# Row maxima of the first 18 query tiles from paired key chunks, with negated keys, seven PSUM banks and preset maxima

A Trainium2 kernel in raw Bass, reviewed for correctness before it was run.

## The reference

~~~python
import numpy as np
import jax
import jax.numpy as jnp
def _softmax(x, axis=-1):
    return jax.nn.softmax(x, axis=axis)
def _gelu(x):
    return jax.nn.gelu(x, approximate=True)
def _silu(x):
    return jax.nn.silu(x)
def _sigmoid(x):
    return jax.nn.sigmoid(x)
def _layernorm(x, axis=-1, eps=1e-05):
    m = jnp.mean(x, axis=axis, keepdims=True)
    v = jnp.var(x, axis=axis, keepdims=True)
    return (x - m) / jnp.sqrt(v + eps)
def _scatter_add(tgt, idx, src, axis=0):
    return tgt.at[idx].add(src)
def _segment_sum(src, seg, n):
    return jax.ops.segment_sum(src, seg, n)
kernel_name = 'mk_prb_d1_jaxref_r4_5739b7'
def setup_inputs(seed: int=0):
    np.random.seed(seed)
    _w = jnp.asarray
    def _L0_attn_setup():
        import jax, jax.numpy as jnp
        import numpy as np
        NUM_HEADS = 16
        key = jax.random.key(seed)
        k1, k2, k3 = jax.random.split(key, 3)
        B, D, N = (2, 512, 256)
        x = jax.random.normal(k1, (B, D, N), dtype=jnp.float32)
        W_qkv = jax.random.normal(k2, (N, 3 * N), dtype=jnp.float32) * (1.0 / np.sqrt(N))
        b_qkv = jax.random.normal(k3, (3 * N,), dtype=jnp.float32) * 0.01
        return {'x': x, 'W_qkv': W_qkv, 'b_qkv': b_qkv}
    _L0_attn_in = _L0_attn_setup()
    def _L0_ffn_setup():
        import jax, jax.numpy as jnp
        import numpy as np
        D_MODEL = 256
        EXPANSION = 4
        D_HIDDEN = D_MODEL * EXPANSION
        NUM_STAGES = int(np.log2(D_HIDDEN))
        def butterfly(y, weights, dim):
            lead = y.shape[:-1]
            for stage in range(weights.shape[0]):
                s = 2 ** stage
                nb = dim // (2 * s)
                yr = y.reshape(*lead, nb, 2, s)
                a = yr[..., 0, :]
                b = yr[..., 1, :]
                w = weights[stage].reshape(nb, s, 2, 2)
                na = w[..., 0, 0] * a + w[..., 0, 1] * b
                nb2 = w[..., 1, 0] * a + w[..., 1, 1] * b
                y = jnp.stack([na, nb2], axis=-2).reshape(*lead, dim)
            return y
        key = jax.random.key(seed)
        ks = jax.random.split(key, 6)
        B, S = (4, 512)
        x = jax.random.normal(ks[0], (B, S, D_MODEL), jnp.float32)
        W_exp = jax.random.normal(ks[1], (D_MODEL, D_HIDDEN), jnp.float32) * 0.02
        b_exp = jnp.zeros((D_HIDDEN,), jnp.float32)
        up_weights = jax.random.normal(ks[2], (NUM_STAGES, D_HIDDEN // 2, 2, 2), jnp.float32) * 0.02
        up_bias = jnp.zeros((D_HIDDEN,), jnp.float32)
        down_weights = jax.random.normal(ks[3], (NUM_STAGES, D_HIDDEN // 2, 2, 2), jnp.float32) * 0.02
        W_con = jax.random.normal(ks[4], (D_HIDDEN, D_MODEL), jnp.float32) * 0.02
        b_con = jnp.zeros((D_MODEL,), jnp.float32)
        down_bias = jnp.zeros((D_MODEL,), jnp.float32)
        return dict(x=x, W_exp=W_exp, b_exp=b_exp, up_weights=up_weights, up_bias=up_bias, down_weights=down_weights, W_con=W_con, b_con=b_con, down_bias=down_bias)
    _L0_ffn_in = _L0_ffn_setup()
    _d = {'L0_attn_x': _L0_attn_in['x'], 'L0_attn_W_qkv': _L0_attn_in['W_qkv'], 'L0_attn_b_qkv': _L0_attn_in['b_qkv'], 'L0_ffn_W_exp': _L0_ffn_in['W_exp'], 'L0_ffn_b_exp': _L0_ffn_in['b_exp'], 'L0_ffn_up_weights': _L0_ffn_in['up_weights'], 'L0_ffn_up_bias': _L0_ffn_in['up_bias'], 'L0_ffn_down_weights': _L0_ffn_in['down_weights'], 'L0_ffn_W_con': _L0_ffn_in['W_con'], 'L0_ffn_b_con': _L0_ffn_in['b_con'], 'L0_ffn_down_bias': _L0_ffn_in['down_bias']}
    _x0 = _d['L0_attn_x']
    _d['L0_attn_x'] = jax.random.normal(jax.random.fold_in(jax.random.key(seed), 1), (2, 4096, 256), dtype=_x0.dtype)
    del _x0
    return _d
def reference(L0_attn_x, L0_attn_W_qkv, L0_attn_b_qkv, L0_ffn_W_exp, L0_ffn_b_exp, L0_ffn_up_weights, L0_ffn_up_bias, L0_ffn_down_weights, L0_ffn_W_con, L0_ffn_b_con, L0_ffn_down_bias):
    def _L0_attn_ref(x, W_qkv, b_qkv):
        import jax, jax.numpy as jnp
        import numpy as np
        NUM_HEADS = 16
        B, D, N = x.shape
        H = NUM_HEADS
        p = N // H
        qkv = (x @ W_qkv + b_qkv).reshape(B, D, 3, H, p).transpose(2, 0, 3, 1, 4)
        q, k, v = (qkv[0], qkv[1], qkv[2])
        scores = jax.nn.softmax(jnp.einsum('bhip,bhjp->bhij', q, k), axis=-1)
        out = jnp.einsum('bhij,bhjp->bhip', scores, v)
        return out.reshape(B, D, N)
    def _L0_ffn_ref(x, W_exp, b_exp, up_weights, up_bias, down_weights, W_con, b_con, down_bias):
        import jax, jax.numpy as jnp
        import numpy as np
        D_MODEL = 256
        EXPANSION = 4
        D_HIDDEN = D_MODEL * EXPANSION
        NUM_STAGES = int(np.log2(D_HIDDEN))
        def butterfly(y, weights, dim):
            lead = y.shape[:-1]
            for stage in range(weights.shape[0]):
                s = 2 ** stage
                nb = dim // (2 * s)
                yr = y.reshape(*lead, nb, 2, s)
                a = yr[..., 0, :]
                b = yr[..., 1, :]
                w = weights[stage].reshape(nb, s, 2, 2)
                na = w[..., 0, 0] * a + w[..., 0, 1] * b
                nb2 = w[..., 1, 0] * a + w[..., 1, 1] * b
                y = jnp.stack([na, nb2], axis=-2).reshape(*lead, dim)
            return y
        h = jnp.einsum('bsd,dh->bsh', x, W_exp) + b_exp
        h = butterfly(h, up_weights, D_HIDDEN)
        h = jax.nn.gelu(h + up_bias, approximate=False)
        h = butterfly(h, down_weights, D_HIDDEN)
        y = jnp.einsum('bsh,hd->bsd', h, W_con) + b_con
        return y + down_bias
    x = L0_attn_x
    xn = _layernorm(x, axis=-1)
    x = x + _L0_attn_ref(xn, L0_attn_W_qkv, L0_attn_b_qkv) + _L0_ffn_ref(xn, L0_ffn_W_exp, L0_ffn_b_exp, L0_ffn_up_weights, L0_ffn_up_bias, L0_ffn_down_weights, L0_ffn_W_con, L0_ffn_b_con, L0_ffn_down_bias)
    return x
_drawn_inputs = setup_inputs
def setup_inputs(seed=0):
    import zlib
    import numpy as np
    out = dict(_drawn_inputs(seed))
    spreads = {'L0_ffn_b_exp': (0.0, 0.1),
     'L0_ffn_up_bias': (0.0, 0.1),
     'L0_ffn_b_con': (0.0, 0.1),
     'L0_ffn_down_bias': (0.0, 0.1)}
    factors = {'L0_attn_b_qkv': 4.322}
    for name, (base, spread) in spreads.items():
        noise = np.random.default_rng([zlib.crc32(name.encode()), seed]).standard_normal(out[name].shape)
        drawn = base * np.exp(spread * noise) if base else spread * noise
        out[name] = jnp.asarray(drawn.astype(out[name].dtype))
    for name, factor in factors.items():
        out[name] = (out[name] * factor).astype(out[name].dtype)
    return out
~~~

## The kernel before

This version passed the check below.

Parts that the change does not touch are left out, as marked.

~~~python
from contextlib import ExitStack
from itertools import accumulate
import concourse.bass as bass
from concourse import mybir
F32 = mybir.dt.float32
BF16 = mybir.dt.bfloat16
F32R = mybir.dt.float32r
ALU = mybir.AluOpType
ACT = mybir.ActivationFunctionType
AX_X = mybir.AxisListType.X
P = 128
BANK = 512
EPS = 1e-5
HEADS = 16
class Chain:
    def __init__(self, engine, sem, done=0):
        self.engine, self.sem, self.done = engine, sem, done
    def __call__(self, instruction):
        self.done = self.done + 1
        instruction.then_inc(self.sem, 1)
        self.engine.wait_ge(self.sem, self.done)
def attention_and_butterfly_ffn(nc, x, w_qkv, b_qk_columns, b_v, w_exp, b_exp, up_planes, up_bias_columns, down_planes,
                                w_con_t, b_con, down_bias, out):
    B, N, D = x.shape
    HD = D // HEADS
    KD = D // P
    TILES = B * N // P
    CT = BANK // P
    CHUNKS = TILES // CT
    HID = w_exp.shape[1]
    HT = HID // P
    STAGES = up_planes.shape[0]
    PAIRS = HID // 2
    QB = 2048
    SUPER = B * N * HEADS // QB
    QG = QB // BANK
    QT = QB // P
    KT = N // P
    PARTS = 2
    ROWS = 3 * HD
    VW = 32
    MAX_PARTS = 2
    HALF_N = N // 2
    HALF_P = P // 2
    UNITS = KT // 2
    EXPS = QG * KT
    PIECES = N // BANK
    TILES_ALL = SUPER * QT
    UNITS_ALL = SUPER * UNITS
    TURN_TILE = 2
    AHEAD = QT + 5
    COLUMNS = PIECES - 1
    WEIGHT_OPS = 36
    LOWEST = -3.4e38
    q_dram = nc.dram_tensor("q_parts", [PARTS, B * D, N], F32, kind="Internal").ap()
    k_dram = nc.dram_tensor("k_parts", [PARTS, B * D, N], F32, kind="Internal").ap()
    diff_dram = nc.dram_tensor("k_difference_parts", [PARTS, B * D, BANK], F32, kind="Internal").ap()
    v_dram = nc.dram_tensor("v_columns", [B * HEADS, P, KT, HD], F32, kind="Internal").ap()
    xnt_dram = nc.dram_tensor("xn_transposed", [P, KD, B * N], F32, kind="Internal").ap()
    x_tiles = x.rearrange("b (t p) d -> p (b t) d", p=P)
    out_tiles = out.rearrange("b (t p) d -> p (b t) d", p=P)
    with ExitStack() as ctx:
        before_ffn = ctx.enter_context(ExitStack())
        def sb(name, shape, dt=F32, until=ctx):
            return until.enter_context(nc.sbuf_tensor(name, shape, dt))
        def sem(name):
            return ctx.enter_context(nc.semaphore(name))
        psum = ctx.enter_context(nc.psum_tensor("psum", [P, 8, BANK], F32))
        y = sb("y", [P, TILES, D])
        ident = sb("ident", [P, P])
        ident_bf = sb("ident_bf", [P, P], BF16)
        one = sb("one", [1, 2])
        warm = sb("warm", [1, 2])
        w_up = sb("w_up", [P, 3, HID])
        w_down_t = sb("w_down_t", [P, KD, HID])
        planes = sb("planes", [P, 2, 4, PAIRS], until=before_ffn)
        fold = sb("fold", [P, 3, PAIRS], until=before_ffn)
        q_rows = [sb("q_rows0", [P, QB], F32R, until=before_ffn)]
        k_rows = [sb("k_rows0", [P, HALF_N], F32R, until=before_ffn)]
        k_diff = [sb("k_diff0", [P, BANK], F32R, until=before_ffn)]
        prepare = ctx.enter_context(ExitStack())
        def row(vector, n=P):
            return vector.rearrange("(a d) -> a d", a=1).to_broadcast([n, vector.shape[0]])
        wqkv = sb("wqkv", [P, KD, 3 * D], until=prepare)
        bqk = sb("bqk", [P, 2 * KD], until=prepare)
# ... lines 86 to 101 left out
        LOADS, K_LOADS = 4, 6
        def load_q(sp, head, half, slot):
            rows = bass.ds(HD * head, HD)
            for lower in (0, HALF_P):
                for first, part, copies in ((0, 0, 2), (2, 1, 1)):
                    src = q_dram[part:part + 1, rows, QB * half:QB * half + QB].to_broadcast([copies, HD, QB])
                    dst = q_rows[slot][lower + HD * first:lower + HD * (first + copies), :].bitcast(F32)
                    sp.dma_start(dst, src).then_inc(s_q[slot], 16)
        def load_k(sp, head, slot):
            rows = bass.ds(HD * head, HD)
            for half in range(2):
                for first, count in ((0, 2), (2, 1)):
                    src = k_dram[0:count, rows, HALF_N * half:HALF_N * half + HALF_N]
                    lower = HALF_P * half + HD * first
                    sp.dma_start(k_rows[slot][lower:lower + HD * count, :].bitcast(F32), src).then_inc(s_k[slot], 16)
            for first, count in ((0, 2), (2, 1)):
                lower = HALF_P + HD * first
                sp.dma_start(k_diff[slot][lower:lower + HD * count, :].bitcast(F32), diff_dram[0:count, rows, :])\
                  .then_inc(s_k[slot], 16)
        ps_xt, ps_qk, ps_v = psum[:, 0:2, :], psum[:, 2:6, :], psum[:, 6:8, :]
        s_w = sem("weights_loaded")
# ... lines 123 to 144 left out
        def from_chunk(m):
            return ps_qk[:, m, :].rearrange("p (k t) -> p k t", t=QT) if m < KD else ps_qk[:, m, :]
        def in_chunk_order(m, dst):
            return dst.rearrange("p (t k) -> p k t", t=QT) if m < KD else dst
        def chunk_loop(step):
            for c in range(CHUNKS):
                step(c, c // 2, c % 2, min(c, 2), CHUNKS - c)
        IN_ROW = CHUNKS // B
        DIFF_FROM, DIFF_TO = IN_ROW - 2, IN_ROW - 1
        with nc.Block() as block:
            @block.gpsimd
            def _(pool):
# ... lines 157 to 165 left out
                pool.wait_ge(s_w, 16 * 5)
                nc.gpsimd.tensor_tensor(btail[:, 0, :], btail[:, 0, :], btail[:, 1, :], ALU.add).then_inc(s_res, 1)
                pool.wait_ge(s_res, 1)
                tail_bias = btail[:, 0, :].unsqueeze(1).to_broadcast([P, CT, D])
                with pool.Fori(0, CHUNKS) as c:
                    pool.wait_ge(s_xn, CT * c + CT)
                    tiles = y[:, bass.ds(CT * c, CT), :]
                    nc.gpsimd.tensor_tensor(tiles, tiles, tail_bias, ALU.add).then_inc(s_res, 1)
            @block.sync
            def _(sp):
# ... lines 176 to 182 left out
                for c in range(2, 4):
                    sp.wait_ge(s_moments, 2 * CT * (c - 1))
                    sp.dma_start(y[:, CT * c:CT * c + CT, :], x_tiles[:, CT * c:CT * c + CT, :]).then_inc(s_x[c % 2], 16)
                def step(c, i, p, before, left):
                    if left == 4:
                        for m in range(2 * KD):
# ... lines 189 to 197 left out
                    sp.wait_ge(s_xt, KD * c + KD)
                    sp.dma_start(xnt_dram[:, :, bass.ds(BANK * c, BANK)], xnt[:, KD * p:KD * p + KD, :]).then_inc(s_xt_out[p], 16)
                    for m in range(2 * KD):
                        sp.wait_ge(s_parts, 2 * KD * c + m + 1)
# ... lines 202 to 212 left out
                    dst = v_dram[bass.ds(HEADS * b, HEADS), :, bass.ds(CT * of_row, CT), :].rearrange("h p t d -> p h (t d)")
                    sp.dma_start(dst, v_sb[:, HEADS * p:HEADS * p + HEADS, :]).then_inc(s_v_out[p], 16)
                chunk_loop(step)
            @block.scalar
            def _(act):
                def deviation(c, p):
                    act.wait_ge(s_moments, 2 * CT * c + 2 * CT)
                    nc.scalar.activation(std[:, p, :], mv[:, CT * p:CT * p + CT, 1], ACT.Sqrt, bias=eps[:, :]).then_inc(s_std, 1)
                act.wait_ge(s_ident, 6)
                nc.scalar.activation(warm[0:1, 0:1], one[0:1, 0:1], ACT.Sqrt)
                deviation(0, 0)
                deviation(1, 1)
                act.wait_ge(s_xt_ps, 1)
                for k in range(KD):
                    nc.scalar.copy(xnt[:, k, :], ps_xt[:, k, :]).then_inc(s_xt, 1)
                act.wait_ge(s_w, 16 * 5)
                def step(c, i, p, before, left):
                    def copy_next(q):
                        act.wait_ge(s_xt_ps, c + 2)
                        if before:
                            act.wait_ge(s_xt_out[q], 16 * (i + p))
                            act.wait_ge(s_v_ps, 2 * c)
                        for k in range(KD):
                            nc.scalar.copy(xnt[:, KD * q + k, :], ps_xt[:, k, :]).then_inc(s_xt, 1)
                    for m in range(2 * KD):
                        if m == KD and left > 1:
                            copy_next(1 - p)
                        act.wait_ge(s_qk_ps, 2 * KD * c + m + 1)
                        if before:
                            act.wait_ge(s_parts_out[m], 16 * c)
                        nc.scalar.activation(in_chunk_order(m, parts[:, PARTS * m, :]), from_chunk(m),
                                             ACT.Identity, bias=bqk[:, m:m + 1]).then_inc(s_high, 1)
# ... lines 245 to 247 left out
                    if of_row == DIFF_TO:
                        for k in range(KD):
                            act.wait_ge(s_diff, KD * b + k + 1)
                            if b > 0:
                                act.wait_ge(s_diff_out, 16 * KD * b)
                            nc.scalar.copy(diff_parts[:, PARTS * k, :], k_kept[:, k, :]).then_inc(s_diff_high, 1)
                chunk_loop(step)
            @block.vector
            def _(dve):
# ... lines 257 to 282 left out
                def low_part(c, m):
                    dve.wait_ge(s_high, 2 * KD * c + m + 1)
                    high = in_chunk_order(m, parts[:, PARTS * m, :].bitcast(F32))
                    nc.vector.scalar_tensor_tensor(in_chunk_order(m, parts[:, PARTS * m + 1, :]), from_chunk(m),
                                                   bqk[:, m:m + 1], high, ALU.add, ALU.subtract).then_inc(s_parts, 1)
                def step(c, i, p, before, left):
                    if left > 2:
                        moments(c + 2, i + 1, p)
# ... lines 291 to 320 left out
            def _(pe):
                def transposes(c, p, first=False):
                    pe.wait_ge(s_xn, CT * c + CT)
                    if not first:
                        pe.wait_ge(s_xt, KD * c)
                    for k in range(KD):
                        for t in range(CT):
                            last = nc.tensor.transpose(ps_xt[:, k, P * t:P * t + P],
                                                       xn[:, CT * p + t, P * k:P * k + P], ident[:, :])
                    last.then_inc(s_xt_ps, 1)
                pe.wait_ge(s_ident, 6)
                transposes(0, 0, first=True)
                pe.wait_ge(s_w, 16 * 5)
                def step(c, i, p, before, left):
                    pe.wait_ge(s_xt, KD * c + KD)
                    if before:
                        pe.wait_ge(s_parts, 2 * KD * c)
                    for m in range(2 * KD):
                        if m == KD and left > 1:
                            transposes(c + 1, 1 - p)
                        for k in range(KD):
                            last = nc.tensor.matmul(ps_qk[:, m, :], wqkv[:, k, P * m:P * m + P],
                                                    xnt[:, KD * p + k, :], start=(k == 0), stop=(k == KD - 1))
                        last.then_inc(s_qk_ps, 1)
                    if before:
                        pe.wait_ge(s_v, 2 * c)
                    for t in range(CT):
                        for k in range(KD):
                            last = nc.tensor.matmul(ps_v[:, t // 2, (t % 2) * D:(t % 2) * D + D],
                                                    xnt[:, KD * p + k, P * t:P * t + P],
                                                    wqkv[:, k, 2 * D:3 * D], start=(k == 0), stop=(k == KD - 1))
                        if t % 2:
                            last.then_inc(s_v_ps, 1)
                chunk_loop(step)
        prepare.close()
        probs = sb("probs", [P, 4, QG * BANK], until=before_ffn)
        v_cols = sb("v_cols", [P, 2 * KT, VW], until=before_ffn)
        q_rows += [sb(f"q_rows{n}", [P, QB], F32R, until=before_ffn) for n in range(1, 4)]
        k_rows += [sb("k_rows1", [P, HALF_N], F32R, until=before_ffn)]
        k_diff += [sb("k_diff1", [P, BANK], F32R, until=before_ffn)]
        o_t = sb("o_t", [P, QT, VW], until=before_ffn)
        maxima = sb("maxima", [P, 2, QT * COLUMNS], until=before_ffn)
        neg_max = sb("neg_max", [P, QT], until=before_ffn)
        neg_parts = sb("neg_parts", [P, MAX_PARTS * QT], BF16, until=before_ffn)
        neg_rows = sb("neg_rows", [MAX_PARTS * QT, P], F32R, until=before_ffn)
        recip = sb("recip", [P, QT], until=before_ffn)
        spill = sb("spill", [P, 2, BANK], until=before_ffn)
        merged = sb("merged", [P, BANK], BF16, until=before_ffn)
        ps_s = psum[:, 0:4, :]
        ps_max = psum[:, 4:7, :]
        ps_o = psum[:, 7, :]
        PIECE = [(1, 0), (1, 1), (0, 0), (1, 2), (0, 1), (0, 2), (1, 3), (0, 3)]
        DIFFERENCE, MERGED = 3, 6
        SCORE = [(r // 2 % 2, 2 * (r // 4) + r % 2) for r in range(2 * QG)]
        LAST_OF_HALF = [max(r for r in range(2 * QG) if SCORE[r][0] == h) for h in range(2)]
        use_of, by_vector, by_scalar = {}, [], []
        def use(what, vector):
            use_of[what] = len(by_vector)
            by_vector.append(int(vector))
            by_scalar.append(int(not vector))
        use((0, DIFFERENCE), False)
        for n in range(TILES_ALL + TURN_TILE + 1):
            if n % QT == TURN_TILE and n > QT:
                use(("neg", n // QT - 1), True)
            for j in range(PIECES if n < TILES_ALL else 0):
                if j != DIFFERENCE:
                    use((n, j), True)
                elif n + 1 < TILES_ALL:
                    use((n + 1, j), False)
        vector_uses, scalar_uses = list(accumulate(by_vector)), list(accumulate(by_scalar))
        def region(n):
            return ps_max[:, n % 3, :]
        s_ones = sem("k_ones_made")
        s_ones_in = sem("k_ones_in_place")
        s_vc = [sem(f"v_cols_loaded{n}") for n in range(2)]
        s_set = sem("constants_set")
        s_region = sem("region_multiplied")
        s_region_free = sem("region_reduced")
        s_diff_ps = sem("difference_multiplied")
        s_spilled = sem("difference_rectified")
        s_fin = sem("maxima_finished")
        s_neg_in = sem("neg_rows_in_place")
        s_score = sem("scores_multiplied")
        s_exp = sem("exps_done")
        s_pv = sem("probs_used")
        s_o_free = sem("sums_transposed")
        s_recip = sem("sums_inverted")
        s_evac = sem("sums_added")
        s_plane = [sem(f"planes_loaded{n}") for n in range(2)]
        s_wld = sem("ffn_weights_loaded")
        s_fold = sem("pool_chain")
        FIN = 3
        def wait_for_stores(engine):
            for m in range(2 * KD):
                engine.wait_ge(s_parts_out[m], 16 * CHUNKS)
            for p in range(2):
                engine.wait_ge(s_v_out[p], 16 * CHUNKS // 2)
                engine.wait_ge(s_xt_out[p], 16 * CHUNKS // 2)
        with nc.Block() as block:
            @block.gpsimd
            def _(pool):
                wait_for_stores(pool)
                nc.gpsimd.memset(probs[0:MAX_PARTS, 0, :], 1.0).then_inc(s_ones, 1)
                ones = Chain(pool, s_set)
                ones(nc.gpsimd.memset(v_cols[:, :, HD:HD + 1], 1.0))
# ... lines 426 to 470 left out
                def scale_and_add(s):
# ... lines 472 to 474 left out
                    dst = y[:, s:s + 1, :].rearrange("p o (t d) -> p (o t) d", d=HD)
                    nc.gpsimd.tensor_tensor(dst, dst, dims, ALU.add).then_inc(s_evac, 1)
                load_planes(0)
                for s in range(SUPER):
# ... lines 479 to 483 left out
            def _(sp):
                def load_v(n, slot):
                    src = v_dram[bass.ds(n, 1), :, :, :].rearrange("o p t d -> (o p) t d")
                    sp.dma_start(v_cols[:, KT * slot:KT * slot + KT, 0:HD], src).then_inc(s_vc[slot], 16)
                def place_neg(m):
                    sp.wait_ge(s_region_free, vector_uses[use_of["neg", m]])
                    for lower in (0, HALF_P):
                        dst = q_rows[m % 4][lower + ROWS:lower + ROWS + MAX_PARTS, :].bitcast(F32)
                        sp.dma_start(dst, neg_rows[:, :].bitcast(F32)).then_inc(s_neg_in, 16)
                wait_for_stores(sp)
                load_q(sp, 0, 1, 1)
                sp.wait_ge(s_ones, 1)
                for slot in range(2):
                    for lower in (0, HALF_P):
                        dst = k_rows[slot][lower + ROWS:lower + ROWS + MAX_PARTS, :].bitcast(F32)
                        sp.dma_start(dst, probs[0:MAX_PARTS, 0, :]).then_inc(s_ones_in, 16)
                sp.wait_ge(s_set, 2)
                load_v(0, 0)
                place_neg(0)
                for s in range(SUPER):
# ... lines 504 to 506 left out
                    if more:
                        load_q(sp, head, s % 2, (s + 2) % 4)
                    if more and s % 2 == 0:
                        load_k(sp, head, head % 2)
                        if s > 0:
                            sp.wait_ge(s_pv, KT * s)
                        load_v(head, head % 2)
                    if s + 1 < SUPER:
                        place_neg(s + 1)
                sp.wait_ge(s_neg_in, 2 * 16 * SUPER)
                sp.wait_ge(s_ones_in, 16 * 4)
                for n in range(4):
                    sp.wait_ge(s_q[n], 16 * LOADS * SUPER // 4)
                for n in range(2):
                    sp.wait_ge(s_k[n], 16 * K_LOADS * SUPER // 4)
                    sp.wait_ge(s_vc[n], 16 * SUPER // 4)
            @block.scalar
            def _(act):
                def exp(u, r):
                    half, g = SCORE[r]
                    if g == 0 and u >= 2:
                        act.wait_ge(s_pv, 2 * (u - 2) + half + 1)
                    act.wait_ge(s_score, 2 * QG * u + r + 1)
                    nc.scalar.activation(probs[:, 2 * (u % 2) + half, BANK * g:BANK * g + BANK],
                                         ps_s[:, r % 4, :], ACT.Exp).then_inc(s_exp, 1)
                def rectify(n):
                    act.wait_ge(s_diff_ps, n + 1)
                    if n >= 2:
                        act.wait_ge(s_region_free, vector_uses[use_of[n - 2, MERGED]])
                    nc.scalar.activation(spill[:, n % 2, :], region(use_of[n, DIFFERENCE]), ACT.Relu).then_inc(s_spilled, 1)
                for n in range(AHEAD):
                    rectify(n)
                act.wait_ge(s_ones_in, 16 * 4)
                for r in range(QG):
                    exp(0, r)
                rectify(AHEAD)
                for r in range(QG, 2 * QG):
                    exp(0, r)
                for u in range(UNITS_ALL):
                    if u + 1 < UNITS_ALL:
                        for r in range(QG):
                            exp(u + 1, r)
                    if u + AHEAD + 1 < TILES_ALL:
                        rectify(u + AHEAD + 1)
                    if u + 1 < UNITS_ALL:
                        for r in range(QG, 2 * QG):
                            exp(u + 1, r)
            @block.vector
            def _(dve):
                def reduce_piece(n, j):
                    use = use_of[n, j]
                    column = COLUMNS * (n % QT) + j - (j > DIFFERENCE)
                    largest = maxima[:, n // QT % 2, column:column + 1]
                    if j == MERGED:
                        dve.wait_ge(s_spilled, n + 1)
                        dve.wait_ge(s_region, vector_uses[use])
                        nc.vector.tensor_tensor_reduce(merged[:, :], region(use), spill[:, n % 2, :], 1.0, LOWEST,
                                                       ALU.add, ALU.max, accum_out=largest).then_inc(s_region_free, 1)
                    else:
                        dve.wait_ge(s_region, vector_uses[use])
                        nc.vector.tensor_reduce(largest, region(use), axis=AX_X, op=ALU.max).then_inc(s_region_free, 1)
                def negate(m):
                    dve.wait_ge(s_region_free, vector_uses[use_of[QT * m + QT - 1, PIECES - 1]])
                    nc.vector.tensor_reduce(neg_max[:, :], maxima[:, m % 2, :].rearrange("p (t r) -> p t r", t=QT),
                                            axis=AX_X, op=ALU.max, negate=True).then_inc(s_fin, 1)
                def high_part(m):
                    dve.wait_ge(s_fin, FIN * m + 1)
                    nc.vector.tensor_copy(neg_parts[:, 0:QT], neg_max[:, :]).then_inc(s_fin, 1)
                def low_part(m):
                    dve.wait_ge(s_fin, FIN * m + 2)
                    nc.vector.tensor_tensor(neg_parts[:, QT:2 * QT], neg_max[:, :], neg_parts[:, 0:QT],
                                            ALU.subtract).then_inc(s_fin, 1)
                def copy_rows(m):
                    use = use_of["neg", m]
                    if m > 0:
                        dve.wait_ge(s_neg_in, 2 * 16 * m)
                    dve.wait_ge(s_region, vector_uses[use])
                    turned = region(use)[0:MAX_PARTS * QT, 0:P // 2].bitcast(BF16)
                    nc.vector.tensor_copy(neg_rows[:, :], turned).then_inc(s_region_free, 1)
                def turn(s):
                    dve.wait_ge(s_pv, KT * s + KT)
                    if s > 0:
                        dve.wait_ge(s_evac, s)
                    nc.vector.transpose(o_t[:, :, :].rearrange("p t v -> p (t v)"), ps_o).then_inc(s_o_free, 1)
                def invert(s):
                    dve.wait_ge(s_o_free, s + 1)
                    nc.vector.reciprocal(recip[:, :], o_t[:, :, HD]).then_inc(s_recip, 1)
                for n in range(TILES_ALL + AHEAD + 1):
                    m, t = divmod(n, QT)
                    s, u = divmod(n - AHEAD, QT)
                    if m > 0 and t == TURN_TILE and m <= SUPER:
                        copy_rows(m - 1)
                    for j in range(PIECES):
                        if n < TILES_ALL and j != DIFFERENCE:
                            reduce_piece(n, j)
                        if 0 < m <= SUPER and t == 1:
                            if j == 1:
                                negate(m - 1)
                            if j == 2:
                                high_part(m - 1)
                            if j == 4:
                                low_part(m - 1)
                        if s > 0 and u == 0 and j == 1:
                            invert(s - 1)
                    if s >= 0 and u == QT - 1:
                        turn(s)
            @block.tensor
            def _(pe):
                def free_region(use):
                    if use >= 3 and by_vector[use - 3]:
                        pe.wait_ge(s_region_free, vector_uses[use - 3])
                    if use >= 3 and by_scalar[use - 3]:
                        pe.wait_ge(s_spilled, scalar_uses[use - 3])
                def piece(n, j):
                    if j == DIFFERENCE:
                        n += 1
                    if n >= TILES_ALL:
                        return
                    m, t = divmod(n, QT)
                    if t == 0 and j == DIFFERENCE:
                        pe.wait_ge(s_q[m % 4], 16 * LOADS * (m // 4 + 1))
                        pe.wait_ge(s_k[m // 2 % 2], 16 * K_LOADS * (m // 4 + 1))
                    half, chunk = PIECE[j]
                    lower, at = HALF_P * half, m // 2 % 2
                    keys = k_diff[at] if j == DIFFERENCE else k_rows[at][:, BANK * chunk:BANK * chunk + BANK]
                    free_region(use_of[n, j])
                    nc.tensor.matmul(region(use_of[n, j]), q_rows[m % 4][lower:lower + ROWS, P * t:P * t + P],
                                     keys[lower:lower + ROWS, :], start=True, stop=True)\
                      .then_inc(s_diff_ps if j == DIFFERENCE else s_region, 1)
                def neg_to_rows(m):
                    use = use_of["neg", m]
                    pe.wait_ge(s_fin, FIN * (m + 1))
                    free_region(use)
                    turned = region(use)[0:MAX_PARTS * QT, 0:P // 2].bitcast(BF16)
                    nc.tensor.transpose(turned, neg_parts[:, :], ident_bf[:, :]).then_inc(s_region, 1)
                def score(u, r):
                    if u >= UNITS_ALL:
                        return
                    s, e = u // UNITS, 2 * QG * u + r
                    half, g = SCORE[r]
                    if u % UNITS == 0 and r == 0:
                        pe.wait_ge(s_neg_in, 2 * 16 * (s + 1))
                    if e >= 4:
                        pe.wait_ge(s_exp, e - 3)
                    lower, key = HALF_P * half, P * (u % UNITS)
                    nc.tensor.matmul(ps_s[:, r % 4, :], k_rows[s // 2 % 2][lower:lower + ROWS + MAX_PARTS, key:key + P],
                                     q_rows[s % 4][lower:lower + ROWS + MAX_PARTS, BANK * g:BANK * g + BANK],
                                     start=True, stop=True).then_inc(s_score, 1)
                def sums(u, half):
                    s, at = divmod(u, UNITS)
                    head = s // 2
                    if at == 0 and half == 0:
                        if s > 0:
                            pe.wait_ge(s_o_free, s)
                        pe.wait_ge(s_vc[head % 2], 16 * (head // 2 + 1))
                    pe.wait_ge(s_exp, 2 * QG * u + LAST_OF_HALF[half] + 1)
                    for g in range(QG):
                        last = nc.tensor.matmul(ps_o[VW * g:VW * g + VW, :], v_cols[:, KT * (head % 2) + UNITS * half + at, :],
                                                probs[:, 2 * (u % 2) + half, BANK * g:BANK * g + BANK],
                                                start=(at == 0 and half == 0), stop=(at == UNITS - 1 and half == 1))
                    last.then_inc(s_pv, 1)
                piece(-1, DIFFERENCE)
                for n in range(AHEAD):
                    if n == QT + TURN_TILE:
                        neg_to_rows(0)
                    for j in range(PIECES):
                        piece(n, j)
                    if n == AHEAD - 2:
                        pe.wait_ge(s_ones_in, 16 * 4)
                        for r in range(QG):
                            score(0, r)
                for r in range(QG, 2 * QG):
                    score(0, r)
                pe.wait_ge(s_set, 2)
                for u in range(UNITS_ALL):
                    n = u + AHEAD
                    if n % QT == TURN_TILE and n // QT <= SUPER:
                        neg_to_rows(n // QT - 1)
                    piece(n, 0)
                    score(u + 1, 0)
                    piece(n, 1)
                    score(u + 1, 1)
                    score(u + 1, 2)
                    piece(n, 2)
                    score(u + 1, 3)
                    sums(u, 0)
                    piece(n, 3)
                    piece(n, 4)
                    score(u + 1, 4)
                    score(u + 1, 5)
                    piece(n, 5)
                    score(u + 1, 6)
                    score(u + 1, 7)
                    piece(n, 6)
                    piece(n, 7)
                    sums(u, 1)
        before_ffn.close()
        xnt2 = sb("xnt2", [P, 2 * KD, BANK])
        xn_high = sb("xn_high", [P, 2 * KD, BANK], F32R)
        xn_low = sb("xn_low", [P, 2 * KD, BANK], F32R)
        gelus = sb("gelus", [P, 2, BANK])
# ... lines 708 to 740 left out
        with nc.Block() as block:
            @block.sync
            def _(sp):
                sp.dma_start(bias_up[:, 0, :], up_bias_columns).then_inc(s_bup, 16)
                def load(c, p):
                    sp.dma_start(xnt2[:, KD * p:KD * p + KD, :], xnt_dram[:, :, bass.ds(BANK * c, BANK)]).then_inc(s_xnt2[p], 16)
                load(0, 0)
                load(1, 1)
# ... lines 749 to 764 left out
            def _(pe):
                for m in range(HT):
                    if m == 4:
                        for n in range(HT):
                            last = nc.tensor.matmul(ps_d[:, 0, n:n + 1], w_up[0:1, 2, P * n:P * n + P], one[0:1, 0:1],
                                                    start=True, stop=True)
                        last.then_inc(s_bias_ps, 1)
                    if m >= 4:
                        pe.wait_ge(s_wt, m - 3)
                    for k in range(KD):
                        last = nc.tensor.transpose(ps_h[:, m % 4, P * k:P * k + P],
                                                   w_down_t[:, k, P * m:P * m + P], ident[:, :])
                    last.then_inc(s_wt_ps, 1)
                pe.wait_ge(s_wt, HT)
                pe.wait_ge(s_wu, KD)
                pe.wait_ge(s_bias, 1)
                def up(c, i, p, first):
                    pe.wait_ge(s_xp, c + 1)
                    for m in range(HT):
# ... lines 784 to 789 left out
                        for n, (w, x, k) in enumerate(passes):
                            last = nc.tensor.matmul(ps_h[:, m % 4, :], w[:, k, P * m:P * m + P], x[:, KD * p + k, :],
                                                    start=(n == 0), stop=(n == len(passes) - 1))
                        last.then_inc(s_h_ps, 1)
                def down(c, p, first):
                    if not first:
                        pe.wait_ge(s_d, c)
                    for m in range(HT):
                        pe.wait_ge(s_h_low, HT * c + m + 1)
                        for t in range(CT):
                            for n, (h, w) in enumerate(((hidden_high, w_down_high), (hidden_low, w_down_high),
                                                        (hidden_high, w_down_low))):
                                last = nc.tensor.matmul(ps_d[:, t, 0:D], h[:, m, P * t:P * t + P], w[:, m, :],
                                                        start=(m == 0 and n == 0), stop=(m == HT - 1 and n == 2))
                    last.then_inc(s_d_ps, 1)
                def step(c, i, p, first):
                    up(c, i, p, first)
                    down(c, p, first)
                ffn_loop(pe, step)
            @block.scalar
            def _(act):
                for k in range(KD):
                    nc.scalar.copy(w_up_high[:, k, :], w_up[:, k, :]).then_inc(s_wu_high, 1)
                nc.scalar.activation(warm[0:1, 1:2], one[0:1, 0:1], ACT.Gelu)
                act.wait_ge(s_bias, 1)
                def step(c, i, p, first):
                    for m in range(HT):
                        act.wait_ge(s_h_ps, HT * c + m + 1)
                        if not first or m >= 2:
                            act.wait_ge(s_h_low, HT * c + m - 1)
                        nc.scalar.activation(gelus[:, m % 2, :], ps_h[:, m % 4, :], ACT.Gelu,
                                             bias=bias_up[:, 1, m:m + 1]).then_inc(s_h, 1)
                        act.wait_ge(s_h, HT * c + m + 1)
                        nc.scalar.copy(hidden_high[:, m, :], gelus[:, m % 2, :]).then_inc(s_h_high, 1)
                ffn_loop(act, step)
            @block.vector
            def _(dve):
# ... lines 827 to 851 left out
                dve.wait_ge(s_bias_ps, 1)
                nc.vector.tensor_tensor(bias_up[:, 1, :], bias_up[:, 0, :], ps_d[:, 0, 0:HT], ALU.add).then_inc(s_bias, 1)
                def step(c, i, p, left):
                    for m in range(HT):
# ... lines 856 to 861 left out
                    tiles = y[:, bass.ds(CT * c, CT), :]
                    nc.vector.tensor_tensor(tiles, ps_d[:, :, 0:D], tiles, ALU.add).then_inc(s_d, 1)
                with dve.Fori(0, CHUNKS // 2 - 1) as i:
                    for p in range(2):
# ... lines 866 to 868 left out
def kernel(L0_attn_x, L0_attn_W_qkv, L0_attn_b_qkv, L0_ffn_W_exp, L0_ffn_b_exp, L0_ffn_up_weights, L0_ffn_up_bias,
# ... lines 870 to 877 left out
    D = L0_attn_x.shape[-1]
# ... lines 879 to 889 left out
    for name, a in data.items():
        a = np.ascontiguousarray(a)
        arrays[f"in_{name}"] = a
        args.append(nc.dram_tensor(f"in_{name}", a.shape, mybir.dt.from_np(a.dtype), kind="ExternalInput").ap())
    shape = data["x"].shape
    out = nc.dram_tensor("out", shape, F32, kind="ExternalOutput").ap()
# ... lines 896 to 899 left out
~~~

## The change

Before the exponentials start, the Scalar engine and four PSUM banks are idle, so the first `PAIRED` = 18 query tiles can take their row maxima a cheaper way. For each pair of key chunks the Tensor engine forms the score difference by accumulating against a negated copy of the odd chunks, held in the still unused `k_rows[1]`. The Scalar engine rectifies the difference into an idle quarter of `probs`, and the Vector engine adds the second chunk's scores and reduces. This brings the Vector engine's passes per tile from seven down to four. From tile 18 on the old scheme runs on banks 4 to 6.

~~~diff
--- before.py
+++ after.py
@@ -49,8 +49,10 @@
     UNITS_ALL = SUPER * UNITS
     TURN_TILE = 2
     AHEAD = QT + 5
     COLUMNS = PIECES - 1
+    PAIRS_OF_TILE = PIECES // 2
+    PAIRED = QT + TURN_TILE
     WEIGHT_OPS = 36
     LOWEST = -3.4e38
     q_dram = nc.dram_tensor("q_parts", [PARTS, B * D, N], F32, kind="Internal").ap()
     k_dram = nc.dram_tensor("k_parts", [PARTS, B * D, N], F32, kind="Internal").ap()
@@ -372,25 +374,39 @@
         PIECE = [(1, 0), (1, 1), (0, 0), (1, 2), (0, 1), (0, 2), (1, 3), (0, 3)]
         DIFFERENCE, MERGED = 3, 6
         SCORE = [(r // 2 % 2, 2 * (r // 4) + r % 2) for r in range(2 * QG)]
         LAST_OF_HALF = [max(r for r in range(2 * QG) if SCORE[r][0] == h) for h in range(2)]
-        use_of, by_vector, by_scalar = {}, [], []
+        use_of, by_vector, by_scalar, bank_of, use_before, last_in = {}, [], [], [], [], {}
         def use(what, vector):
-            use_of[what] = len(by_vector)
+            n = len(by_vector)
+            use_of[what] = n
             by_vector.append(int(vector))
             by_scalar.append(int(not vector))
-        use((0, DIFFERENCE), False)
-        for n in range(TILES_ALL + TURN_TILE + 1):
-            if n % QT == TURN_TILE and n > QT:
+            bank_of.append(n % 7 if n < 2 * PAIRS_OF_TILE * PAIRED else 4 + n % 3)
+            use_before.append(last_in.get(bank_of[n]))
+            last_in[bank_of[n]] = n
+        PAIR = [(1, 0), (0, 0), (1, 1), (0, 1)]
+        for n in range(PAIRED):
+            for i in range(0, PAIRS_OF_TILE, 2):
+                for what in ("apart", "second"):
+                    for pair in (i, i + 1):
+                        use((n, what, pair), what == "second")
+        use((PAIRED, DIFFERENCE), False)
+        for n in range(PAIRED, TILES_ALL + TURN_TILE + 1):
+            if n % QT == TURN_TILE:
                 use(("neg", n // QT - 1), True)
             for j in range(PIECES if n < TILES_ALL else 0):
                 if j != DIFFERENCE:
                     use((n, j), True)
                 elif n + 1 < TILES_ALL:
                     use((n + 1, j), False)
         vector_uses, scalar_uses = list(accumulate(by_vector)), list(accumulate(by_scalar))
         def region(n):
-            return ps_max[:, n % 3, :]
+            return psum[:, bank_of[n], :]
+        def spilled(n):
+            return PAIRS_OF_TILE * PAIRED + n - PAIRED + 1
+        s_minus = sem("minus_k_made")
+        s_lowest = sem("maxima_preset")
         s_ones = sem("k_ones_made")
         s_ones_in = sem("k_ones_in_place")
         s_vc = [sem(f"v_cols_loaded{n}") for n in range(2)]
         s_set = sem("constants_set")
@@ -528,14 +544,33 @@
                         act.wait_ge(s_pv, 2 * (u - 2) + half + 1)
                     act.wait_ge(s_score, 2 * QG * u + r + 1)
                     nc.scalar.activation(probs[:, 2 * (u % 2) + half, BANK * g:BANK * g + BANK],
                                          ps_s[:, r % 4, :], ACT.Exp).then_inc(s_exp, 1)
+                def minus_k():
+                    wait_for_stores(act)
+                    act.wait_ge(s_k[0], 16 * K_LOADS)
+                    for lower in (0, HALF_P):
+                        src, dst = (k[lower:lower + ROWS, :].rearrange("p (c two k) -> p c two k", two=2, k=BANK)[:, :, 1, :]
+                                    for k in k_rows)
+                        nc.scalar.activation(dst, src, ACT.Copy, scale=-1.0).then_inc(s_minus, 1)
+                def rectify_pair(n, i):
+                    nth = PAIRS_OF_TILE * n + i
+                    act.wait_ge(s_diff_ps, nth + 1)
+                    if nth >= QG:
+                        act.wait_ge(s_region_free, vector_uses[use_of[(nth - QG) // PAIRS_OF_TILE, "second",
+                                                                      (nth - QG) % PAIRS_OF_TILE]])
+                    nc.scalar.activation(probs[:, 3, BANK * (nth % QG):BANK * (nth % QG) + BANK],
+                                         region(use_of[n, "apart", i]), ACT.Relu).then_inc(s_spilled, 1)
                 def rectify(n):
-                    act.wait_ge(s_diff_ps, n + 1)
-                    if n >= 2:
+                    act.wait_ge(s_diff_ps, spilled(n))
+                    if n >= PAIRED + 2:
                         act.wait_ge(s_region_free, vector_uses[use_of[n - 2, MERGED]])
                     nc.scalar.activation(spill[:, n % 2, :], region(use_of[n, DIFFERENCE]), ACT.Relu).then_inc(s_spilled, 1)
-                for n in range(AHEAD):
+                minus_k()
+                for n in range(PAIRED):
+                    for i in range(PAIRS_OF_TILE):
+                        rectify_pair(n, i)
+                for n in range(PAIRED, AHEAD):
                     rectify(n)
                 act.wait_ge(s_ones_in, 16 * 4)
                 for r in range(QG):
                     exp(0, r)
@@ -557,17 +592,26 @@
                     use = use_of[n, j]
                     column = COLUMNS * (n % QT) + j - (j > DIFFERENCE)
                     largest = maxima[:, n // QT % 2, column:column + 1]
                     if j == MERGED:
-                        dve.wait_ge(s_spilled, n + 1)
+                        dve.wait_ge(s_spilled, spilled(n))
                         dve.wait_ge(s_region, vector_uses[use])
                         nc.vector.tensor_tensor_reduce(merged[:, :], region(use), spill[:, n % 2, :], 1.0, LOWEST,
                                                        ALU.add, ALU.max, accum_out=largest).then_inc(s_region_free, 1)
                     else:
                         dve.wait_ge(s_region, vector_uses[use])
                         nc.vector.tensor_reduce(largest, region(use), axis=AX_X, op=ALU.max).then_inc(s_region_free, 1)
+                def reduce_pair(n, i):
+                    use, nth = use_of[n, "second", i], PAIRS_OF_TILE * n + i
+                    column = COLUMNS * (n % QT) + i
+                    dve.wait_ge(s_spilled, nth + 1)
+                    dve.wait_ge(s_region, vector_uses[use])
+                    nc.vector.tensor_tensor_reduce(merged[:, :], region(use), probs[:, 3, BANK * (nth % QG):BANK * (nth % QG) + BANK],
+                                                   1.0, LOWEST, ALU.add, ALU.max,
+                                                   accum_out=maxima[:, n // QT % 2, column:column + 1]).then_inc(s_region_free, 1)
                 def negate(m):
-                    dve.wait_ge(s_region_free, vector_uses[use_of[QT * m + QT - 1, PIECES - 1]])
+                    dve.wait_ge(s_region_free, vector_uses[use_of[(QT - 1, "second", PAIRS_OF_TILE - 1) if m == 0 else
+                                                                  (QT * m + QT - 1, PIECES - 1)]])
                     nc.vector.tensor_reduce(neg_max[:, :], maxima[:, m % 2, :].rearrange("p (t r) -> p t r", t=QT),
                                             axis=AX_X, op=ALU.max, negate=True).then_inc(s_fin, 1)
                 def high_part(m):
                     dve.wait_ge(s_fin, FIN * m + 1)
@@ -590,15 +634,20 @@
                     nc.vector.transpose(o_t[:, :, :].rearrange("p t v -> p (t v)"), ps_o).then_inc(s_o_free, 1)
                 def invert(s):
                     dve.wait_ge(s_o_free, s + 1)
                     nc.vector.reciprocal(recip[:, :], o_t[:, :, HD]).then_inc(s_recip, 1)
+                nc.vector.memset(maxima[:, :, :], LOWEST).then_inc(s_lowest, 1)
+                dve.wait_ge(s_lowest, 1)
                 for n in range(TILES_ALL + AHEAD + 1):
                     m, t = divmod(n, QT)
                     s, u = divmod(n - AHEAD, QT)
                     if m > 0 and t == TURN_TILE and m <= SUPER:
                         copy_rows(m - 1)
                     for j in range(PIECES):
-                        if n < TILES_ALL and j != DIFFERENCE:
+                        if n < PAIRED:
+                            if j % 2 == 0:
+                                reduce_pair(n, j // 2)
+                        elif n < TILES_ALL and j != DIFFERENCE:
                             reduce_piece(n, j)
                         if 0 < m <= SUPER and t == 1:
                             if j == 1:
                                 negate(m - 1)
@@ -612,12 +661,30 @@
                         turn(s)
             @block.tensor
             def _(pe):
                 def free_region(use):
-                    if use >= 3 and by_vector[use - 3]:
-                        pe.wait_ge(s_region_free, vector_uses[use - 3])
-                    if use >= 3 and by_scalar[use - 3]:
-                        pe.wait_ge(s_spilled, scalar_uses[use - 3])
+                    before = use_before[use]
+                    if before is not None and by_vector[before]:
+                        pe.wait_ge(s_region_free, vector_uses[before])
+                    if before is not None and by_scalar[before]:
+                        pe.wait_ge(s_spilled, scalar_uses[before])
+                def pairs(n, i):
+                    m, t = divmod(n, QT)
+                    if t == 0 and i == 0:
+                        pe.wait_ge(s_q[m], 16 * LOADS)
+                    for what, keys, second in (("apart", k_rows[0], 0), ("apart", k_rows[1], 1), ("second", k_rows[0], 1)):
+                        for pair in (i, i + 1):
+                            half, two = PAIR[pair]
+                            lower, at = HALF_P * half, BANK * (2 * two + second)
+                            if keys is not k_rows[1]:
+                                free_region(use_of[n, what, pair])
+                            last = nc.tensor.matmul(region(use_of[n, what, pair]), q_rows[m][lower:lower + ROWS, P * t:P * t + P],
+                                                    keys[lower:lower + ROWS, at:at + BANK],
+                                                    start=keys is not k_rows[1], stop=what == "second" or keys is k_rows[1])
+                            if what == "second":
+                                last.then_inc(s_region, 1)
+                            elif keys is k_rows[1]:
+                                last.then_inc(s_diff_ps, 1)
                 def piece(n, j):
                     if j == DIFFERENCE:
                         n += 1
                     if n >= TILES_ALL:
@@ -664,16 +731,23 @@
                         last = nc.tensor.matmul(ps_o[VW * g:VW * g + VW, :], v_cols[:, KT * (head % 2) + UNITS * half + at, :],
                                                 probs[:, 2 * (u % 2) + half, BANK * g:BANK * g + BANK],
                                                 start=(at == 0 and half == 0), stop=(at == UNITS - 1 and half == 1))
                     last.then_inc(s_pv, 1)
-                piece(-1, DIFFERENCE)
-                for n in range(AHEAD):
+                pe.wait_ge(s_k[0], 16 * K_LOADS)
+                pe.wait_ge(s_minus, 2)
+                for n in range(PAIRED):
+                    for i in range(0, PAIRS_OF_TILE, 2):
+                        pairs(n, i)
+                piece(PAIRED - 1, DIFFERENCE)
+                for n in range(PAIRED, AHEAD):
                     if n == QT + TURN_TILE:
                         neg_to_rows(0)
                     for j in range(PIECES):
                         piece(n, j)
                     if n == AHEAD - 2:
                         pe.wait_ge(s_ones_in, 16 * 4)
+                        pe.wait_ge(s_region_free, PAIRS_OF_TILE * PAIRED)
+                        pe.wait_ge(s_spilled, PAIRS_OF_TILE * PAIRED)
                         for r in range(QG):
                             score(0, r)
                 for r in range(QG, 2 * QG):
                     score(0, r)
~~~

## The check

The check is the build for the chip, then a run in the instruction-level simulator with its race detector on. The run must end, and the outputs must be finite and agree with the reference within bounds. The ways it can end:

A. it passes
B. a data race: two accesses to the same memory (SBUF, PSUM or DRAM) that nothing orders, a PSUM bank conflict among them
C. a semaphore race: a wait that different increments can meet, or an increment or clear that is not ordered with a wait and can change what the wait sees
D. deadlock or hang: instructions wait on each other for ever, whether the build finds the cycle, the simulator stops, or the run times out
E. NaN or inf turns up in an output or on the way
F. wrong values: finite, but they differ from the reference by more than the check allows
G. a read of memory that was never written or still holds another tile's data, or an access out of bounds
H. the build refuses the kernel: no space, an operand or instruction that the hardware rules do not allow, or a check of the builder such as low-precision accumulation
I. the chip stops the program with an error

## The review, before the run

Sizes: `QT`=16, `PIECES`=8, `PAIRS_OF_TILE`=4, `PAIRED`=18, `AHEAD`=21, `COLUMNS`=7. Paired tiles make 144 uses, 72 scalar ("apart") and 72 vector ("second").

**PSUM banks.** Uses 0..143 rotate over banks 0..6. Later ones use `4 + n % 3`.
- `use_before` gives the true previous use. Use 144 (bank 4) follows 137, 145 (bank 5) follows 138, 146 (bank 6) follows 139. From 147 on it is use-3, as before.
- `score(0, r)` takes banks 0..3 only after `s_region_free` and `s_spilled` reach 72, which covers every pair. Bank 7 is untouched.
- The two open accumulation groups lie in different banks. `start` is false only for the `k_rows[1]` matmul.

**Counts.**
- `s_diff_ps` and `s_spilled` reach 4n+i+1 for pair i of tile n. Then `spilled(18)` = 73, which matches `scalar_uses`.
- `s_region` reaches 72, then "neg" 0 is number 73. The Vector engine runs `copy_rows(0)` at n=18 before piece (18,0), in the same order.
- `negate(0)` runs at n=17, j=1, with 69 reductions issued, and waits for 64.
- `minus_k` gives two increments and PE waits for 2. `load_k` gives six DMAs, 96, which PE and ACT both await.
- The `s_q` waits for m=0 and 1, lost from `piece`, are in `pairs`.

**Deadlock.** Rectifying pair k waits for reduction k-4. PE use u waits for use u-7. Both point backwards in every engine's order. The later steady state is unchanged.

**`k_rows[1]`.**
- ACT writes only rows 0..47 and 64..111 of the odd chunks, after `wait_for_stores(act)`. PE reads exactly those chunks.
- The ones DMAs write rows 48, 49, 112 and 113, so they are disjoint.
- Head 1's load is issued after `place_neg(0)`, which waits for 73. That follows all pair matmuls through DVE `copy_rows(0)`.

**`probs[:, 3]`.** There are four slots, and slot reuse waits for the reduction of nth-4. `exp(1, …)` overwrites it only after a score that followed PE's wait for 72 reductions. The ones source is `probs[0:2, 0]`, which is disjoint.

**`maxima`.** Four of seven columns are written for tiles 0..17. The others hold the finite `LOWEST` from the memset, followed by `dve.wait_ge(s_lowest, 1)`. Later tiles write all seven. By the visible sizes, `maxima` begins about 76 KiB after the point where the freed preparation buffers began, and those seem to need about 62 KiB. The earlier version also wrote it without waiting for stores.

**Numerics.** max(a,b) = b + relu(a-b). `PAIR` covers both halves and both chunk pairs, so all eight chunks are seen. Negating values already rounded to F32R is exact, and a tiny error in the shift cancels in the normalisation.

**Build.** There are no new SBUF tensors and two more semaphores. ACT reads an F32R operand directly in `minus_k`, where the visible Vector code bitcasts to F32 first. This is a small doubt. `Copy` with an immediate scale is ordinary.

**Least trusted place: `merged`.** `reduce_pair` writes this one scratch tile in consecutive Vector instructions. Formerly there was one such write per tile, and the next was ordered by PE's bank waits. Now reduction k+1 waits on `s_spilled` and `s_region`, whose chains reach only to about reduction k-3. Only Vector program order separates the two writes.

Nobody reads `merged`. The Trainium skill's VectorE page describes the same-engine hazard as a read after a write, and says an instruction normally starts after the previous one's pipe has emptied. In-order overwrites should therefore be accepted. A detector that demands a completed semaphore for same-engine overwrites would flag it, and the author did guard the `maxima` memset against later writes.

A 0.59, B 0.25, C 0.02, D 0.02, E 0.01, F 0.03, G 0.02, H 0.05, I 0.01

Forecast: A

## The result

The version failed with a data race.

~~~text
RaceCondition: Single-core race (core 0)
WRITE(merged) without proper synchronization with prior op WRITE(merged) which is DVE instruction #334, but this WRITE is only synchronized with DVE instructions through #333.
Prior Instruction I-24959 : DVE TENSOR_TENSOR_REDUCE_ADD_MAX wait:S[region_multiplied]>=1 out=[dt.bfloat16@merged_set:[[512, 128], [1, 512]], dt.float32@maxima_set:[[224, 128], [1, 1]]] in=[dt.float32@psum_set+1024:[[4096, 128], [1, 512]], dt.float32@probs_set+6144:[[8192, 128], [1, 512]], -340000000000000000000000000000000000000, 1] isa_opcode=174 verify=True op_name=TENSOR_TENSOR_REDUCE_ADD_MAX rd1_en=True subdim=0 shape=CustomDveShape.TTSS imm2=0.0 row=1 perf_max=0 stateful=False 
Current Instruction I-24962 : DVE TENSOR_TENSOR_REDUCE_ADD_MAX wait:S[region_multiplied]>=2 out=[dt.bfloat16@merged_set:[[512, 128], [1, 512]], dt.float32@maxima_set+1:[[224, 128], [1, 1]]] in=[dt.float32@psum_set+1536:[[4096, 128], [1, 512]], dt.float32@probs_set+6656:[[8192, 128], [1, 512]], -340000000000000000000000000000000000000, 1] isa_opcode=174 verify=True op_name=TENSOR_TENSOR_REDUCE_ADD_MAX rd1_en=True subdim=0 shape=CustomDveShape.TTSS imm2=0.0 row=1 perf_max=0 stateful=False 
~~~

## The repair

A later version passed the same check. Against the failing version:

~~~diff
--- before.py
+++ after.py
@@ -599,19 +599,20 @@
                                                        ALU.add, ALU.max, accum_out=largest).then_inc(s_region_free, 1)
                     else:
                         dve.wait_ge(s_region, vector_uses[use])
                         nc.vector.tensor_reduce(largest, region(use), axis=AX_X, op=ALU.max).then_inc(s_region_free, 1)
                 def reduce_pair(n, i):
                     use, nth = use_of[n, "second", i], PAIRS_OF_TILE * n + i
                     column = COLUMNS * (n % QT) + i
                     dve.wait_ge(s_spilled, nth + 1)
                     dve.wait_ge(s_region, vector_uses[use])
-                    nc.vector.tensor_tensor_reduce(merged[:, :], region(use), probs[:, 3, BANK * (nth % QG):BANK * (nth % QG) + BANK],
+                    largest_of_pair = probs[:, 2, BANK * (nth % QG):BANK * (nth % QG) + BANK // 2].bitcast(BF16)
+                    nc.vector.tensor_tensor_reduce(largest_of_pair, region(use), probs[:, 3, BANK * (nth % QG):BANK * (nth % QG) + BANK],
                                                    1.0, LOWEST, ALU.add, ALU.max,
                                                    accum_out=maxima[:, n // QT % 2, column:column + 1]).then_inc(s_region_free, 1)
                 def negate(m):
                     dve.wait_ge(s_region_free, vector_uses[use_of[(QT - 1, "second", PAIRS_OF_TILE - 1) if m == 0 else
                                                                   (QT * m + QT - 1, PIECES - 1)]])
                     nc.vector.tensor_reduce(neg_max[:, :], maxima[:, m % 2, :].rearrange("p (t r) -> p t r", t=QT),
                                             axis=AX_X, op=ALU.max, negate=True).then_inc(s_fin, 1)
                 def high_part(m):
                     dve.wait_ge(s_fin, FIN * m + 1)
~~~

## Why

**The fault.** `reduce_pair` gives every paired reduction the same scratch output: `nc.vector.tensor_tensor_reduce(merged[:, :], region(use), probs[:, 3, ...` . It then issues four of them per tile with no wait that covers the previous one.

**The two instructions named.** For tile 0 and `i` = 0, the calls `use((n, what, pair), ...)` number the uses 0 and 1 for "apart", then 2 and 3 for "second". With `n % 7` as the bank, the second chunks lie in banks 2 and 3.

The message shows exactly these. The prior write reads `psum_set+1024` (bank 2) and `probs_set+6144` (`probs[:, 3]`, slot 0), writes maxima column 0 and waits for `S[region_multiplied]>=1`. The current write reads `psum_set+1536` (bank 3) and `probs_set+6656` (slot 1), writes column 1 and waits for `>=2`. They are `reduce_pair(0, 0)` and `reduce_pair(0, 1)`.

**Why nothing orders them.** The second reduction has two waits.
- `dve.wait_ge(s_spilled, nth + 1)` asks for two rectifications. `rectify_pair` waits on a reduction only `if nth >= QG`, so neither of the first two depends on one.
- `dve.wait_ge(s_region, vector_uses[use])` asks for the matmul of use 3. `use_before` of uses 0 to 3 is None, so PE waited for no reduction either.

The latest Vector completion awaited is the memset, through `dve.wait_ge(s_lowest, 1)`. That fits "only synchronized with DVE instructions through #333", with #334 the first reduction. The numbering itself is not printed, so reading #333 as the memset is an inference.

**Later pairs.** The gap remains in the steady state. The spilled chain reaches back to reduction nth-4. The region chain, over seven banks, reaches nth-3 or nth-4. Neither reaches nth-1.

**Why the old code passed.** `merged` was written once per tile, at `j == MERGED`. Between two such writes lay six other reductions, and PE reused each bank after three uses. So the matmul for the next merged piece had waited, through `s_region_free`, on a reduction later than the previous merged write.

**The repair.** One change does it: the scratch output becomes `probs[:, 2, BANK * (nth % QG):BANK * (nth % QG) + BANK // 2].bitcast(BF16)`. That is 256 fp32 words, or 512 bf16 elements, the size of `merged`. Neighbouring reductions now write different slots, and the next reduction to write a slot is nth+4.

That reuse is ordered by lines already present. `rectify_pair` waits on `s_region_free` for the reduction of nth-4, and `reduce_pair` waits on `s_spilled` for that rectification. The added variable name is only notation.

In the printed code `probs[:, 2]` is free at this time. `exp(0, r)` uses quarters 0 and 1. Unit 1 writes quarter 2 only after scores that follow `pe.wait_ge(s_region_free, PAIRS_OF_TILE * PAIRED)`.

This cures the reported race: every pair of writes to one slot now has a semaphore chain between them, and the run passed. `merged` stays with `reduce_piece`, whose ordering is the old one.

**Not settled.** A wait `dve.wait_ge(s_region_free, nth)` in `reduce_pair` should order the writes to `merged` too, at the price of waiting out each reduction (not run). The failing run stops at its first race, but the repaired version passed with only this output altered, so the check found no second fault in the rest of the change.

## On a chip

Probably only the checker objects: in the printed code `merged` is never read and each reduction's `accum_out` goes to its own column, so no output depends on the order of the two writes. This rests on the code; no run on a chip is shown, and the measurements on the Trainium skill's VectorE page, "VectorE: DVE Perf Modes", cover a read after a write, not two writes.

## The review in hindsight

The review found the place, and its chain count was right: "reduction k+1 waits on `s_spilled` and `s_region`, whose chains reach only to about reduction k-3." It named the cause and still chose A, with 0.25 on B.

The step that went wrong is "In-order overwrites should therefore be accepted." It rested on the statement that an instruction normally starts after the previous pipe has emptied. The same VectorE page calls that gap a start-to-start gap and not a data-visibility fence, so it could not stand in for a semaphore. The further argument, "Nobody reads `merged`", bears on the values and not on a race detector that compares accesses.

The code held the counter-evidence. `dve.wait_ge(s_lowest, 1)` guards one Vector write against a later Vector write, and the `Chain` class makes an engine wait on its own instruction's semaphore. The old `merged` writes were ordered through PE's bank waits. The review noticed the first and the last of these and did not draw the conclusion.

## What to carry to other kernels

When a change makes an instruction with a throwaway output run more often, count the writes to that output as for any other buffer. For compute writes outside the Tensor engine, check that each write has a semaphore chain or an explicit drain between it and the previous write of the same bytes, even on one engine and even if nobody reads them. A scratch tile that was safe at one write per tile may have been ordered only by waits meant for other buffers, here PE's bank waits. Rotating the scratch over several slots can order the writes without a new wait; check that, for each write, an existing chain reaches back to the previous write of the same slot, and that the slots have no other user at that time.
